# A change to a kernel

A Trainium2 kernel in raw Bass. Each change is traced through the code before it is run; then its result is given, and at the end why.

## The inputs

The reference program's inputs, by name, type and shape:

~~~text
L0_attn_hidden_states: float32 [8, 256, 256]
L0_attn_wq: float32 [256, 2048]
L0_attn_wk: float32 [256, 512]
L0_attn_wv: float32 [256, 512]
L0_attn_wo: float32 [2048, 256]
L0_attn_query_scale: float32 [128]
L0_attn_key_scale: float32 [128]
L0_ffn_Wg: float32 [8, 256, 256]
L0_ffn_Wu: float32 [8, 256, 256]
L0_ffn_Wd: float32 [8, 256, 256]
L0_ffn_Ga: float32 [2, 256, 64]
L0_ffn_Gb: float32 [2, 64, 256]
L0_ffn_Ua: float32 [2, 256, 64]
L0_ffn_Ub: float32 [2, 64, 256]
L0_ffn_Da: float32 [2, 256, 64]
L0_ffn_Db: float32 [2, 64, 256]
L0_ffn_Wr: float32 [256, 8]
L0_ffn_temperature: float32 [1]
L0_c: float32 [8, 256]
L0_wmod: float32 [256, 1536]
~~~

## The kernel

This version passes the check below. Parts that the changes do not touch are left out, as marked.

~~~python
from contextlib import ExitStack
import numpy as np
import concourse.bass as bass
from concourse import mybir
F32 = mybir.dt.float32
F32R = mybir.dt.float32r
ALU = mybir.AluOpType
ACT = mybir.ActivationFunctionType
AX_X = mybir.AxisListType.X
P = 128
B, S, E = 8, 256, 256
H, KV, D = 16, 4, 128
# ... lines 13 to 16 left out
TT = S // P
KT = E // P
NT = B * TT
SLOTS = H // 2
QKV = (2 * KV + H) * D
CHUNK = 512
CHUNKS = QKV // CHUNK
CENTER = 1.0 / np.e
LOWER, UPPER = 0.5 - float(np.log(4.0 / 3.0)), 0.5
SCALE = 1.0 / float(np.sqrt(D)) / CAP
ORDER = (NL, NL + 1, *range(NL), *range(NL + 2, NE))
LOW = {e: n for e, n in enumerate(ORDER) if n < NL}
# ... lines 29 to 47 stand in the diff
FIRST_OF = {e: min(m for m, tile in enumerate(TILES) if tile[0] == e) for e in range(NE)}
LAST_OF = {e: max(m for m, tile in enumerate(TILES) if tile[0] == e) for e in range(NE)}
SLOT_UP = {59: [0], 60: [1], 61: [2], 62: [3], 63: [4], 64: [5, 6], 65: [7]}
# ... lines 51 to 58 stand in the diff
SLOT_ROUTE |= {ROUTE_FROM[LATE - 1] + at: [(LATE - 1, n) for n in pieces] for at, pieces in
               {0: (0,), 2: (1, 2), 4: (3, 4), 5: (5, 6), 6: (7, 8), 7: (9, 10), 8: (11, 12)}.items()}
LATE_ROUTE = {2 * NEXT + 3: [0], 2 * NEXT + 4: [1, 2], 2 * NEXT + 5: [3, 4], 2 * NEXT + 6: [5, 6, 7], 2 * NEXT + 7: [8, 9, 10, 11, 12]}
LATE_ROUTE_EXP = {NEXT + 2: 0, NEXT + 3: 1}
LOW_STEPS = {NEXT + 1: [0, 1], NEXT + 2: [2], NEXT + 4: [3], NEXT + 5: [4, 5]}
EXPERT_STEPS = {FIRST_OF[e] - 2: [(e, 0), (e, 1), (e, 2)] for e in range(3, NE)}
EXPERT_STEPS |= {FIRST_OF[2] - 2: [(2, 0), (2, 1)], FIRST_OF[2] - 1: [(2, 2)]}
# ... lines 66 to 73 stand in the diff
    b, i = divmod(s, SLOTS)
    first = [(0, p) for p in FIRST_PROJ.get(s, ())]
    return first + [(b + later, p) for later, p in SLOT_PROJ[i] if 0 < b + later < B]
def turns_of(s):
# ... lines 78 to 83 stand in the diff
def second(s, place):
    b, i = divmod(s, SLOTS)
    return b - 1 if i == place and 1 <= b < B else None
def turn_list():
    order = [(("h", 0), 0)]
    for s in range(FIRST, LAST + 1):
# ... lines 90 to 108 left out
def last_with(kind, n):
    return max((g for g in range(n) if kind(g) == kind(n)), default=None)
def down_before(d):
    m, half = divmod(d, 2)
    return max((2 * w + half for w in range(m) if TILES[w][1] == TILES[m][1]), default=None)
def build(nc, a, out):
# ... lines 115 to 118 left out
    def sb(name, shape, dt=F32):
        offset = at[0]
        at[0] += -(-4 * int(np.prod(shape[1:])) // 32) * 32
        return place(name, shape, dt, offset)
    def ps(name, shape):
        return ctx.enter_context(nc.psum_tensor(name, shape, F32))
    def sem(name):
        return ctx.enter_context(nc.semaphore(name))
    with ctx:
# ... lines 128 to 130 left out
        powers = sb("powers", [P, 18])
# ... lines 132 to 141 left out
        kcol = sb("kcol", [P, 1])
        stats2 = sb("stats2", [P, TT, 6])
        stats = sb("stats", [P, TT, 6])
        mv = sb("mv", [P, TT, 2])
# ... lines 146 to 155 stand in the diff
        cT = sb("cT", [P, KT, B])
        scT = sb("scT", [P, KT, B])
        wo_at = at[0]
        wo_hi = sb("wo_hi", [P, H, E], F32R)
# ... lines 160 to 162 left out
        for par in (1, 0):
# ... lines 164 to 166 left out
            vaug[par] = sb(f"vaug{par}", [P, TT, KV, D + 1])
# ... lines 168 to 173 left out
        probs = sb("probs", [P, 2, 2 * 2 * S])
        o_rows = sb("o_rows", [P, TT, 2, D])
# ... lines 176 to 183 left out
        prod = sb("prod", [P, 2, 2, 4, D])
        rows_at = at[0]
        rows = sb("rows", [P, RING, 4, D])
        sq_at = at[0]
        sq = sb("sq", [P, 2, 4, D])
        h_hi = sb("h_hi", [P, KT, S], F32R)
        h_lo = sb("h_lo", [P, KT, S], F32R)
        cs_at = at[0]
        cs = sb("cs", [P, TT, 2, D])
# ... lines 193 to 218 left out
        def raw_w(c):
            kind, n = LOADS[c]
            return raw_p[:, n] if kind == "w" else raw_o[:, n % RAW_RING]
        wmod_sb = x_all[:, TT:TT + 6 * KT, :].rearrange("p (k j) e -> p k (j e)", k=KT)
        grow, gabs, gsgn, gfin = (spare[0:B, n, :] for n in range(4))
        gates_dram = nc.dram_tensor("gate_rows_dram", (B, 2 * E), F32, kind="Internal").ap()
        ps_proj = ps("ps_proj", [P, 2, 512])
        ps_turn = ps("ps_turn", [P, 2, 512])
        ps_s = ps("ps_s", [P, 2, 512])
        ps_o = ps("ps_o", [P, 512])
        ps_y = ps("ps_y", [P, 512])
        ps_g = [ps_proj[:, 0, :], ps_s[:, 0, :]]
        ps_u = [ps_proj[:, 1, :], ps_s[:, 1, :]]
        ps_d = [ps_turn[:, 1, :], ps_o[:]]
        x_in = [sem("x_first"), sem("x_rest")]
        raw_in = [sem(f"raw_in{n}") for n in range(len(LOADS))]
        expert_in = [sem("expert_in0"), sem("expert_in1")]
# ... lines 236 to 241 stand in the diff
        low_in = sem("low_in")
        out_done = sem("out_done")
        silu_c = sem("silu_c")
        mod_cols = sem("mod_cols")
# ... lines 246 to 264 left out
        proj_ready = sem("proj_ready")
        square_ready = sem("square_ready")
        summed = sem("summed")
        rotated = sem("rotated")
# ... lines 269 to 274 stand in the diff
        v_ready = sem("v_ready")
        k_hi = sem("k_hi")
        k_split = sem("k_split")
        q_hi = sem("q_hi")
# ... lines 279 to 330 left out
        def _(sp):
# ... lines 332 to 352 left out
            def gate(b):
                sp.dma_start(gates_a[:, b % 2, :], gates_dram[b, 0:E].unsqueeze(0).broadcast_to([P, E])).then_inc(gates_in[b % 2], 16)
# ... lines 355 to 363 left out
            sp.wait_ge(h2_split, 1 + max(BATCH_OF_H2.index(b) for b in (4, 5)))
# ... lines 365 to 372 left out
            sp.dma_start(gates_b[:], gates_dram[:, E:2 * E].unsqueeze(0).broadcast_to([P, B, E])).then_inc(gates_b_in, 16)
# ... lines 374 to 384 left out
        def _(pe):
            def three(dst, hi, lo, w_h, w_l, first, last):
                pe.matmul(dst, hi, w_h, start=first, stop=False, skip_group_check=True)
                pe.matmul(dst, hi, w_l, start=False, stop=False, skip_group_check=True)
                return pe.matmul(dst, lo, w_h, start=False, stop=last, skip_group_check=True)
            def modulation_columns(dst, blocks):
                for j, block_of in enumerate(blocks):
                    for et in range(KT):
                        for k in range(KT):
                            at = block_of * E + et * P
                            mm = pe.matmul(dst[:, (2 * j + et) * B:(2 * j + et + 1) * B], wmod_sb[:, k, at:at + P],
                                           scT[:, k, :], start=(j == 0 and et == 0 and k == 0), stop=(k == KT - 1),
                                           skip_group_check=True)
                mm.then_inc(mod_cols, 1)
            def bank_free(n, bank):
# ... lines 400 to 402 left out
                kind, *of = key
                if kind == "h":
                    pe.wait_ge(h_split, of[0] + 1)
                elif kind == "h2":
                    pe.wait_ge(h2_mod, 2 * of[0] + 2)
                elif kind == "l":
                    pe.wait_ge(logits_read, of[0] + 1)
                elif kind == "o":
# ... lines 411 to 413 left out
                else:
                    pe.wait_ge(q_split, NQ * of[0] + of[1] - TT + 1)
# ... lines 416 to 425 left out
            def turn_rows(b, r):
                bank = bank_of(("r", b, r))
                bank_free(TURN[("r", b, r)], bank)
                pe.wait_ge(rows_ready, NR * b + r + 1)
                for i in range(4):
                    mm = pe.transpose(ps_turn[:, bank, i * P:(i + 1) * P], rows[:, (NR * b + r) % RING, i, :], ident[:])
                mm.then_inc(rope_turned, 1)
            def turn_o(s):
                bank = bank_of(("o", s))
                bank_free(TURN[("o", s)], bank)
                pe.wait_ge(o_rows_ready, TT * s + TT)
                for t in range(TT):
                    for h in range(2):
# ... lines 439 to 452 stand in the diff
                    pe.wait_ge(w_lo_done, LOADS.index(("w", c)) + 1)
                for k in range(KT):
                    mm = three(ps_proj[:, u % 2, :], h_hi[:, k, t * P:(t + 1) * P], h_lo[:, k, t * P:(t + 1) * P],
                               w_hi[:, c, k, :], w_lo[:, c, k, :], k == 0, k == KT - 1)
                mm.then_inc(proj_ready, 1)
            def scores(s):
                b, i = divmod(s, SLOTS)
                g, pair = divmod(i, 2)
                pe.wait_ge(q_split, NQ * b + 2 + 2 * g)
# ... lines 462 to 464 left out
                for t in range(TT):
                    q = slice(2 * pair, 2 * pair + 2)
                    mm = three(ps_s[:, t, :], kT_hi[b % 2][:, t, g, :], kT_lo[b % 2][:, t, g, :],
# ... lines 468 to 470 left out
            def weighted(s, t):
                b, i = divmod(s, SLOTS)
# ... lines 473 to 475 left out
                if i == 0:
                    pe.wait_ge(v_ready, TT * b + TT)
                if s == 0 and t == 0:
                    pe.wait_ge(mod_ready, 4)
                for h in range(2):
                    for k in range(TT):
                        at = (2 * k + h) * S + t * P
                        mm = pe.matmul(ps_o[:, h * (D + 1):(h + 1) * (D + 1)], probs[:, s % 2, at:at + P],
                                       vaug[b % 2][:, k, i // 2, :], start=(h == 0 and k == 0), stop=(k == TT - 1),
                                       skip_group_check=True)
                mm.then_inc(pv_ready, 1)
            def out_proj(s):
                b, pair = divmod(s, SLOTS)
# ... lines 489 to 491 left out
                if b == 0:
                    pe.wait_ge(w_lo_done, LOADS.index(("o", pair // 2)) + 1)
# ... lines 494 to 508 left out
            def router_logits(b):
# ... lines 510 to 513 left out
                for t in range(TT):
                    for k in range(KT):
                        mm = pe.matmul(ps_turn[:, bank, t * NE:(t + 1) * NE], h2f[b][:, k, t * P:(t + 1) * P], wr[:, k, :],
                                       start=(t == 0 and k == 0), stop=(k == KT - 1), skip_group_check=True)
                mm.then_inc(logits_ready, 1)
            def up(g):
                m, f = divmod(g, 2)
# ... lines 521 to 523 left out
                if e == 0:
                    pe.wait_ge(h2_split, 1 + max(BATCH_OF_H2.index(b) for b in (2 * n, 2 * n + 1)))
                pair = up_pair(g)
                if (was := last_with(up_pair, g)) is not None:
                    pe.wait_ge(mid_done, was + 1)
                elif pair == 0:
                    pe.wait_ge(rotated, NR * B)
# ... lines 531 to 537 left out
            def down(d):
                m, half = divmod(d, 2)
# ... lines 540 to 543 left out
                if (was := last_with(down_bank, d)) is not None:
                    pe.wait_ge(acc_done, 2 * was + 2)
# ... lines 546 to 561 left out
            def low_rank(i):
                e, m3 = divmod(i, 3)
# ... lines 564 to 570 left out
                for k in range(KT):
                    mm = pe.matmul((ps_y[:], ps_turn[:, 0, :])[i % 2][:, k * F:(k + 1) * F], lowA[:, e, m3, k * P:(k + 1) * P],
                                   lowB[:, e, m3, :], start=(k == 0), stop=True, skip_group_check=True)
                mm.then_inc(low_ready, 1)
            def slot(s):
                units, turns = units_of(s), turns_of(s)
# ... lines 577 to 580 left out
                if live(s - 1):
                    weighted(s - 1, 0)
                for bb, p in units[:1]:
                    project(bb, p)
                for g in SLOT_UP.get(s, ())[:1]:
# ... lines 586 to 596 stand in the diff
                if (b2 := second(s, 6)) is not None:
                    turn_h2(b2)
                if (b2 := second(s, 7)) is not None:
                    router_logits(b2)
# ... lines 601 to 603 left out
                    out_proj(s - 2)
                for g in SLOT_UP.get(s, ())[1:]:
                    up(g)
            def keep_busy(count):
# ... lines 608 to 614 stand in the diff
            turn_h(0)
            keep_busy(6)
            slot(FIRST)
            keep_busy(4)
            slot(FIRST + 1)
            pe.wait_ge(wmod_in[1], 16)
            modulation_columns(ps_o[:], (3, 4))
            for j, block_of in enumerate((2, 5)):
                for k in range(KT):
                    mm = pe.matmul(ps_y[0:B, j * E:(j + 1) * E], scT[:, k, :],
                                   wmod_sb[:, k, block_of * E:(block_of + 1) * E],
                                   start=(j == 0 and k == 0), stop=(k == KT - 1), skip_group_check=True)
            mm.then_inc(mod_rows, 1)
            for s in range(FIRST + 2, LAST + 1):
                if s <= 0:
                    keep_busy(4)
# ... lines 631 to 643 left out
            down(2 * len(TILES) - 1)
        @block.scalar
        def _(act):
            act.dma_start(cT[:], a["cT"]).then_inc(c_in, 16)
# ... lines 648 to 653 stand in the diff
                kind, n = LOADS[c]
                dst = w_hi[:, n] if kind == "w" else wo_hi[:, 4 * n:4 * n + 4, :].rearrange("p (k h) e -> p k (h e)", k=KT)
                act.wait_ge(raw_in[c], 16)
                if c >= CHUNKS:
                    act.wait_ge(w_lo_done, CHUNKS)
                act.activation(dst, raw_w(c), ACT.Copy).then_inc(w_hi_done, 1)
# ... lines 660 to 681 left out
            def h_head(b):
                act.wait_ge(h_mod, 2 * b + 2)
                if b:
                    act.wait_ge(proj_ready, NP * b)
                act.activation(h_hi[:].rearrange("p k s -> p (k s)"), ps_turn[:, bank_of(("h", b)), :], ACT.Copy).then_inc(h_hi_done, 1)
# ... lines 687 to 694 stand in the diff
                        act.wait_ge(prologue_done, 3)
# ... lines 696 to 704 stand in the diff
                act.wait_ge(rope_turned, NR * b + r + 1)
                if b == 0:
                    act.wait_ge(prologue_done, 1)
                if b >= 2:
                    act.wait_ge(scores_ready, SLOTS * (b - 1))
                act.activation(kT_hi[b % 2][:, r], ps_turn[:, bank, :].rearrange("p (h q) -> p h q", h=KV), ACT.Copy,
                               scale=kcol[:, 0:1]).then_inc(k_hi, 1)
            def q_head(b, r):
                kind, g, t = ROT[r]
                bank = bank_of(("r", b, r))
                act.wait_ge(rope_turned, NR * b + r + 1)
                if (group := 4 * b + g) >= 2:
                    act.wait_ge(scores_ready, 2 * group - 2)
                act.activation(qT_hi[g % 2][:, :, t * P:(t + 1) * P], ps_turn[:, bank, :].rearrange("p (h q) -> p h q", h=4),
                               ACT.Copy).then_inc(q_hi, 1)
            def turned(b, r):
                if ROT[r][0] == "k":
                    k_head(b, r)
                else:
                    q_head(b, r)
            def soft(s):
# ... lines 726 to 732 stand in the diff
            def expo(s):
                act.wait_ge(tanh_done, TT * s + TT)
                if s >= 2:
                    act.wait_ge(pv_ready, TT * (s - 1))
                act.activation(probs[:, s % 2, :], ps_s[:].rearrange("p k n -> p (k n)"), ACT.Exp, scale=CAP).then_inc(exp_done, 1)
            def o_head(s):
                bank = bank_of(("o", s))
                act.wait_ge(o_turned, s + 1)
                act.activation(oT_hi[:].rearrange("p t h q -> p (t h q)"), ps_turn[:, bank, :], ACT.Copy).then_inc(o_hi, 1)
            def modulate2(b):
                bank = bank_of(("h2", b))
                act.wait_ge(h2_turned, b + 1)
                if b == 0:
                    act.wait_ge(mod_ready, 4)
                for k in range(KT):
                    act.activation(h2f[b][:, k, :], ps_turn[:, bank, k * S:(k + 1) * S], ACT.Identity,
# ... lines 749 to 755 stand in the diff
                if e in LOW:
                    act.wait_ge(we_added, 3 * LOW[e] + m3 + 1)
                else:
                    act.wait_ge(expert_in[e % 2], 16 * (e // 2 + 1))
                if e == 0:
                    act.wait_ge(pv_ready, TT * SLOTS * (B - 1))
                elif e == 1:
                    act.wait_ge(proj_ready, NP * B)
# ... lines 764 to 767 left out
                act.activation(we_hi[e % 2][:, sl, :], raw_e[:, e % 2, sl, :], ACT.Copy).then_inc(we_hi_done, 1)
# ... lines 769 to 777 left out
            def mid_head(g):
                m, f = divmod(g, 2)
# ... lines 780 to 782 left out
                act.activation(mid_hi[:, m % 2, f, :], mid[:, f, :], ACT.Copy, scale=0.5 if g < SMOOTH else 1.0).then_inc(mid_hi_done, 1)
# ... lines 784 to 791 left out
            def slot(s):
                units, turns = units_of(s), turns_of(s)
                if live(s):
                    soft(s)
                if live(s - 2):
                    o_head(s - 2)
                if live(s):
# ... lines 799 to 809 stand in the diff
                if s % SLOTS == 1 and 0 <= s < ALL - SLOTS:
                    norm_rows(s // SLOTS + 1)
                if (b2 := second(s, 4)) is not None:
                    second_rows(b2)
# ... lines 814 to 816 left out
                if (b2 := second(s, 6)) is not None:
                    modulate2(b2)
                for b2 in SLOT_H2.get(s, ()):
                    h2_head(b2)
                for e, m3 in SLOT_EXPERT.get(s, ()):
                    split_e(e, m3)
# ... lines 823 to 829 stand in the diff
                    gate_of(g)
                    mid_head(g)
            def columns(n, src):
                cols = src[:, 0:4 * B].rearrange("p (j b) -> p b j", b=B)
                act.wait_ge(mod_cols, n + 1)
                act.activation(modc[:, :, 4 * n:4 * n + 2], cols[:, :, 0:2], ACT.Copy).then_inc(mod_ready, 1)
                act.activation(modc[:, :, 4 * n + 2:4 * n + 4], cols[:, :, 2:4], ACT.Copy, bias=1.0).then_inc(mod_ready, 1)
            columns(0, ps_s[:, 0, :])
            act.wait_ge(mod_ready, 2)
# ... lines 839 to 844 stand in the diff
            act.wait_ge(mod_rows, 1)
            act.activation(grow, ps_y[0:B, :], ACT.Copy).then_inc(gate_rows, 1)
            for s in range(FIRST + 2, LAST + 1):
                slot(s)
# ... lines 849 to 864 left out
        def _(dve):
            def norm_stats(b):
                dve.wait_ge(x_in[0] if b == 0 else x_in[1], 16)
                if b:
                    dve.wait_ge(ln_rstd, b)
                for t in range(TT):
                    dve.bn_stats(stats[:, t, :], x_all[:, TT * b + t, :]).then_inc(ln_dve, 1)
                dve.wait_ge(ln_dve, 4 * b + 2)
                if b:
                    dve.wait_ge(ln_done, 2 * b)
                for t in range(TT):
                    dve.bn_aggr(mv[:, t, :], stats[:, t, :]).then_inc(ln_dve, 1)
# ... lines 877 to 881 left out
            def head_w(c):
                kind, n = LOADS[c]
                dve.wait_ge(raw_in[c], 16)
                dve.tensor_copy(w_hi[:, n], raw_w(c)).then_inc(w_first, 1)
            def split_w(c):
                kind, n = LOADS[c]
                lo, hi = (w_lo[:, n], w_hi[:, n]) if kind == "w" else (
                    v[:, 4 * n:4 * n + 4, :].rearrange("p (k h) e -> p k (h e)", k=KT) for v in (wo_lo, wo_hi))
                dve.wait_ge(w_hi_done, c) if c else dve.wait_ge(w_first, 1)
                dve.tensor_tensor(lo, raw_w(c), hi, ALU.subtract).then_inc(w_lo_done, 1)
            def h_tail(b):
                dve.wait_ge(h_hi_done, b + 1)
# ... lines 894 to 924 stand in the diff
                src = ps_turn[:, bank, :].rearrange("p (h q) -> p h q", h=4)
                if kind == "k":
                    dve.wait_ge(k_hi, TT * b + r + 1)
                    dve.scalar_tensor_tensor(kT_lo[b % 2][:, r], src, kcol[:, 0:1], kT_hi[b % 2][:, r],
                                             ALU.mult, ALU.subtract).then_inc(k_split, 1)
                else:
                    q = slice(t * P, (t + 1) * P)
                    dve.wait_ge(q_hi, NQ * b + r - TT + 1)
                    dve.tensor_tensor(qT_lo[g % 2][:, :, q], src, qT_hi[g % 2][:, :, q], ALU.subtract).then_inc(q_split, 1)
            def normalise(s, t):
                o = ps_o[:, 0:2 * (D + 1)].rearrange("p (h d) -> p h d", h=2)
                dve.wait_ge(pv_ready, TT * s + t + 1)
                dve.reciprocal(rden[:, t, :], o[:, :, D]).then_inc(rden_done, 1)
# ... lines 938 to 940 left out
                dve.tensor_tensor(o_rows[:, t], o[:, :, 0:D], rden[:, t, :].unsqueeze(2).broadcast_to([P, 2, D]),
# ... lines 942 to 947 left out
            def residual(b):
                dve.wait_ge(gates_in[b % 2], 16 * (b // 2 + 1))
                dve.wait_ge(y_ready, b + 1)
                ga = gates_a[:, b % 2, :].unsqueeze(1).broadcast_to([P, TT, E])
# ... lines 952 to 954 left out
                dve.tensor_tensor(xb, y, xb, ALU.add).then_inc(x_updated, 1)
# ... lines 956 to 963 left out
            def gate_values():
# ... lines 965 to 968 left out
                dve.tensor_scalar(gsgn, gsgn, -1.0, None, ALU.add).then_inc(gate_rows, 1)
# ... lines 970 to 976 left out
            def h2_tail(b):
                cols = slice(b % 2 * S, (b % 2 + 1) * S)
                dve.wait_ge(h2_hi_done, 1 + BATCH_OF_H2.index(b))
                dve.tensor_tensor(h2_lo[b // 2][:, :, cols], h2f[b][:], h2_hi[b // 2][:, :, cols], ALU.subtract).then_inc(h2_split, 1)
            def fold(i):
                low, m3 = divmod(i, 3)
# ... lines 983 to 986 left out
                dve.tensor_tensor(raw_e[:, e % 2, sl, :], (ps_y[:], ps_turn[:, 0, :])[i % 2].rearrange("p (k f) -> p k f", k=2),
                                  raw_e[:, e % 2, sl, :], ALU.add).then_inc(we_added, 1)
# ... lines 989 to 992 left out
            def product(g):
# ... lines 994 to 998 left out
                if g < SMOOTH:
                    dve.scalar_tensor_tensor(mid[:, f, :], silu[:, f, :], 1.0, ps_g[pair], ALU.add, ALU.mult).then_inc(smooth_done, 1)
# ... lines 1001 to 1004 left out
            def mid_tail(g):
                m, f = divmod(g, 2)
# ... lines 1007 to 1012 left out
            def accumulate(d):
                m, half = divmod(d, 2)
# ... lines 1015 to 1022 left out
                for t in range(2):
# ... lines 1024 to 1026 left out
                    if e == NE - 1:
# ... lines 1028 to 1031 left out
                        if n == LATE:
                            dve.wait_ge(acc_done, 2 * d + t + 1)
                            dve.tensor_tensor(acc[n][:, at_t, :], acc[n][:, at_t, :], part[:, half, t, :], ALU.add).then_inc(last_add, 1)
                    elif (was := down_before(d)) is None:
                        dve.tensor_scalar(acc[n][:, at_t, :], src, w, None, ALU.mult).then_inc(acc_done, 1)
                    else:
                        dve.wait_ge(acc_done, 2 * was + t + 1)
                        dve.scalar_tensor_tensor(acc[n][:, at_t, :], src, w, acc[n][:, at_t, :], ALU.mult, ALU.add).then_inc(acc_done, 1)
            count = [0]
            def route(g, piece):
# ... lines 1042 to 1047 left out
                def per_tile(v):
                    return r_s[:, v, :].unsqueeze(2).broadcast_to([P, 4, NE])
                fb_j = r_fb[:].unsqueeze(2).broadcast_to([P, 4, NE, NE])
                fb_e = r_fb[:].unsqueeze(3).broadcast_to([P, 4, NE, NE])
                if piece == 0:
                    dve.wait_ge(small_in, 48)
                    dve.wait_ge(logits_read, 2 * g + 2)
                    step(dve.reciprocal(r_s[:, 0, 0:1], temp[:]))
                    step(dve.tensor_scalar(r_a[:], logits, r_s[:, 0, 0:1], -80.0, ALU.mult, ALU.max))
                elif piece == 1:
                    dve.wait_ge(router_act, 3 * g + 1)
                    step(dve.tensor_scalar(r_c[:], r_b[:], 1.0, None, ALU.add))
                    step(dve.reciprocal(r_a[:], r_c[:]))
                    step(dve.tensor_scalar(r_b[:], r_a[:], -CENTER, None, ALU.add))
# ... lines 1062 to 1065 left out
                elif piece == 3:
                    dve.wait_ge(router_act, 3 * g + 3)
                    step(dve.tensor_tensor(r_b[:], r_w[:], wf, ALU.mult))
                    step(dve.tensor_reduce(r_s[:, 1, :], r_b[:], AX_X, ALU.add))
# ... lines 1070 to 1076 left out
                elif piece == 6:
                    step(dve.tensor_tensor(eq[:], eq[:], tri[:].unsqueeze(1).broadcast_to([P, 4, NE, NE]), ALU.mult))
                elif piece == 7:
                    step(dve.tensor_tensor(gt[:], gt[:], eq[:], ALU.add))
                elif piece == 8:
                    step(dve.tensor_reduce(r_a[:], gt[:], AX_X, ALU.add))
                    step(dve.scalar_tensor_tensor(r_c[:], r_a[:], 1.5, r_fb[:], ALU.is_lt, ALU.mult))
                elif piece == 9:
                    step(dve.tensor_reduce(r_s[:, 3, :], r_c[:], AX_X, ALU.add))
                    step(dve.tensor_scalar(r_s[:, 4, :], r_s[:, 3, :], 1e-8, None, ALU.max))
                    step(dve.reciprocal(r_s[:, 5, :], r_s[:, 4, :]))
                elif piece == 10:
                    step(dve.tensor_tensor(r_s[:, 6, :], r_s[:, 5, :], r_s[:, 2, :], ALU.mult))
                    step(dve.tensor_tensor(r_a[:], r_c[:], per_tile(6), ALU.mult))
                    step(dve.tensor_tensor(r_c[:], r_a[:], r_b[:], ALU.add))
                elif piece == 11:
                    step(dve.tensor_reduce(r_s[:, 1, :], r_c[:], AX_X, ALU.add))
                    step(dve.tensor_scalar(r_s[:, 3, :], r_s[:, 1, :], 1e-8, None, ALU.max))
                else:
                    step(dve.reciprocal(r_s[:, 4, :], r_s[:, 3, :]))
                    step(dve.tensor_tensor(wf, r_c[:], per_tile(4), ALU.mult))
            def slot(s, pending):
                b, i = divmod(s, SLOTS)
                units, turns = units_of(s), turns_of(s)
                if i == 2 and 1 <= b <= B:
# ... lines 1102 to 1126 stand in the diff
                if turns_h(s):
                    h_tail(b + 1)
                if i == 2 and 1 <= b <= B:
                    statistics(b - 1)
                if i == 3 and b >= 1:
# ... lines 1132 to 1137 stand in the diff
                    if (e, m3) in ((0, 0), (0, 1)):
                        split_first(m3)
                for b2 in SLOT_H2.get(s, ()):
                    h2_tail(b2)
# ... lines 1142 to 1149 left out
            norm_stats(0)
# ... lines 1151 to 1153 left out
            dve.memset(vaug[0][:, :, :, D:D + 1], 1.0).then_inc(prologue_done, 1)
            dve.memset(vaug[1][:, :, :, D:D + 1], 1.0).then_inc(prologue_done, 1)
            head_w(0)
            split_w(0)
            h_tail(0)
            split_w(1)
            pending = []
            for s in range(FIRST, LAST + 1):
# ... lines 1162 to 1190 left out
        def _(pool):
            def inv_std(b):
                pool.wait_ge(ln_dve, 4 * b + 4)
                if b:
                    pool.wait_ge(ln_done, 2 * b)
                pool.tensor_tensor(veps[:], mv[:, :, 1], powers[:, 8:8 + TT], ALU.add).then_inc(veps_done, 1)
                pool.wait_ge(veps_done, b + 1)
                if b == 0:
                    pool.tensor_tensor(rstd[:], veps[:], powers[:, 4:4 + TT], ALU.pow).then_inc(ln_rstd, 1)
                    return
                pool.tensor_tensor(minus[:], mv[:, :, 0], powers[:, 16:16 + TT], ALU.mult).then_inc(ln_minus, 1)
                pool.tensor_tensor(rstd[:], veps[:], powers[:, 4:4 + TT], ALU.pow).then_inc(ln_pow, 1)
                pool.wait_ge(ln_minus, b)
                pool.wait_ge(ln_pow, b)
                pool.tensor_tensor(shift[:], minus[:], rstd[:], ALU.mult).then_inc(ln_rstd, 1)
            def inv_std2(b):
                of = slice(TT * b, TT * b + TT)
                pool.wait_ge(x2_aggr, TT * b + TT)
                pool.tensor_tensor(veps2[:, of], mv2[:, of, 1], powers[:, 8:8 + TT], ALU.add).then_inc(ln2_veps, 1)
                pool.wait_ge(ln2_veps, b + 1)
                pool.tensor_tensor(shift2[:, of], mv2[:, of, 0], powers[:, 16:16 + TT], ALU.mult).then_inc(ln2_minus, 1)
                pool.tensor_tensor(rstd2[:, of], veps2[:, of], powers[:, 4:4 + TT], ALU.pow).then_inc(ln2_pow, 1)
                pool.wait_ge(ln2_minus, b + 1)
# ... lines 1214 to 1246 stand in the diff
                pool.wait_ge(exp_done, s + 1)
                late, early = cross[0][:, :, P:S], cross[1][:, :, 0:P]
                pool.affine_select(late, late, pattern=[[0, 2], [-1, P]], base=0, channel_multiplier=1,
                                   compare_op=ALU.is_ge, fill=zero).then_inc(masked, 1)
# ... lines 1251 to 1257 left out
            def last_part(n):
                for half in range(2):
# ... lines 1260 to 1263 left out
                    pool.tensor_tensor(acc[n][:, sl, :], acc[n][:, sl, :], part[:, half], ALU.add).then_inc(final_add, 1)
            def rest_of_output(n):
# ... lines 1266 to 1268 left out
                for half in range(2):
                    sl = slice(2 * half, 2 * half + 2)
                    gb = gates_b[:, 2 * n + half, :].unsqueeze(1).broadcast_to([P, TT, E])
                    pool.tensor_tensor(acc[n][:, sl, :], acc[n][:, sl, :], gb, ALU.mult).then_inc(base_mul, 1)
                    pool.wait_ge(base_mul, 2 * n + half + 1)
                    pool.tensor_tensor(acc[n][:, sl, :], acc[n][:, sl, :], x_all[:, 4 * n + 2 * half:4 * n + 2 * half + 2, :],
                                       ALU.add).then_inc(base_done, 1)
# ... lines 1276 to 1294 stand in the diff
                return units[1:]
            pool.memset(probs[:, 0, 0:P], 0.0).then_inc(zeroed, 1)
            zero = pool.to_reg(0.0)
            pool.wait_ge(powers_in, 16)
            inv_std(0)
            pending = []
            for s in range(FIRST, LAST + 1):
# ... lines 1302 to 1311 left out
def tables():
    half = D // 2
# ... lines 1314 to 1318 left out
    powers = np.empty((P, 16 + TT), np.float32)
    powers[:, :4], powers[:, 4:8], powers[:, 8:12], powers[:, 12:16], powers[:, 16:] = 0.5, -0.5, LN_EPS, EPS, -1.0
    number = np.array(ORDER)
    tri = np.ascontiguousarray(np.broadcast_to((number[None, :] < number[:, None]).astype(np.float32), (P, NE, NE)))
    return {
        "cs": np.ascontiguousarray(np.stack([cos, sin], axis=1).reshape(TT, P, 2, D).transpose(1, 0, 2, 3)),
        "powers": powers, "tri": tri, "ident": np.eye(P, dtype=np.float32),
    }
def kernel(**inputs):
# ... lines 1328 to 1336 left out
    arrays = {
# ... lines 1338 to 1347 left out
        "temp": np.broadcast_to(v["ffn_temperature"].reshape(1, 1), (P, 1)),
# ... lines 1349 to 1352 left out
    aps = {n[3:]: nc.dram_tensor(n, x.shape, mybir.dt.from_np(x.dtype), kind="ExternalInput").ap() for n, x in arrays.items()}
    out = nc.dram_tensor("out", (P, NT, E), F32, kind="ExternalOutput").ap()
# ... lines 1355 to 1357 left out
~~~

## The check

Each version is built for the chip and then run in the instruction-level simulator with its race detector on. The run must end, and the outputs must be finite and agree with the reference within bounds. A version can fail by a data race, a semaphore race, a deadlock, NaN or inf, wrong values, a read of memory that it has not written, or a refusal by the build. The simulator fills memory that was never written with NaN and refuses most reads of bytes that still belong to an earlier tile.

## Change 1, to the kernel above

~~~diff
--- before.py
+++ after.py
@@ -29,19 +29,23 @@
 WK, WQ, WV = 0, (1, 2, 4, 5), 3
 PROJ = [("k", 0, 0), ("k", 0, 1), ("q", 0, 0), ("q", 0, 1), ("v", 0, 0), ("q", 1, 0),
         ("q", 1, 1), ("v", 0, 1), ("q", 2, 0), ("q", 2, 1), ("q", 3, 0), ("q", 3, 1)]
+PROJ_FIRST = [("k", 0, 0), ("k", 0, 1), ("q", 0, 0), ("q", 0, 1), ("v", 0, 0), ("v", 0, 1),
+              ("q", 1, 0), ("q", 1, 1), ("q", 2, 0), ("q", 2, 1), ("q", 3, 0), ("q", 3, 1)]
 NP = len(PROJ)
 ROT = [u for u in PROJ if u[0] != "v"]
 NR = len(ROT)
 NQ = NR - TT
 RING = 4
+NORMS = 4
 SLOT_PROJ = [[(0, 8)], [(0, 9), (0, 10)], [(0, 11)], [(1, 0), (1, 1)], [(1, 2)], [(1, 3), (1, 4)], [(1, 5)], [(1, 6), (1, 7)]]
 SLOT_TURN = [[(0, 5)], [(0, 6)], [(0, 7)], [(0, 8), (0, 9)], [(1, 0)], [(1, 1), (1, 2)], [(1, 3)], [(1, 4)]]
 ALL = B * SLOTS
 FIRST, LAST = -3, ALL + 1
 FIRST_PROJ = {-3: (0, 1), -2: (2, 3), -1: (4, 5), 0: (6, 7), 1: (8, 9), 2: (10, 11)}
-FIRST_TURN = {-2: (0, 1), -1: (2, 3), 0: (4,), 1: (5,), 2: (6, 7), 3: (8, 9)}
+FIRST_TURN = {-2: (0, 1), -1: (2, 3), 1: (4, 5), 2: (6, 7), 3: (8, 9)}
+FIRST_NORM = [2, 3, 0, 1]
 LOADS = [("w", 0), ("w", 1), ("w", 3), ("w", 2), ("w", 4), ("w", 5), ("o", 0), ("o", 1), ("o", 2), ("o", 3)]
-SLOT_SPLIT = {-3: [2], -2: [3], -1: [4], 0: [5], 1: [6], 3: [7], 5: [8], 7: [9]}
+SLOT_SPLIT = {-3: [2], -2: [3], -1: [4], 1: [5], 2: [6], 3: [7], 5: [8], 7: [9]}
 RAW_RING = 3
 LATE = NT // 4 - 1
 TILES = [(e, n) for e in range(2) for n in range(LATE)] + [(0, LATE), (1, LATE)] + [(e, n) for e in range(2, NE) for n in range(NT // 4)]
@@ -51,8 +55,9 @@
 SLOT_DOWN = {61: [0], 62: [1], 63: [2], 64: [3], 65: [4, 5]}
 NEXT = 4
 SMOOTH = 14
-SLOT_H2 = {56: [0], 57: [1], 59: [2, 4], 60: [3, 5], 63: [6]}
-SLOT_EXPERT = {57: [(0, 0)], 58: [(0, 1)], 60: [(0, 2)], 62: [(1, 0), (1, 1)], 63: [(1, 2)]}
+SLOT_H2 = {52: [0], 53: [1], 55: [2], 56: [3], 59: [4], 60: [5], 63: [6]}
+H2_AFTER = [2, 4, 7, 8]
+SLOT_EXPERT = {57: [(0, 0), (0, 1)], 60: [(0, 2)], 62: [(1, 0), (1, 1)], 63: [(1, 2)]}
 ROUTE_FROM = {g: 16 * g + 24 for g in range(LATE)}
 SLOT_ROUTE = {ROUTE_FROM[g] + at: [(g, n)] for g in range(LATE - 1) for n, at in enumerate((0, 2, 3, 5, 6, 7, 8, 9, 10, 11, 12, 13, 14))}
 SLOT_ROUTE_EXP = {ROUTE_FROM[g] + at: (g, n) for g in range(LATE) for n, at in enumerate((1, 3 if g == LATE - 1 else 4))}
@@ -66,8 +71,12 @@
 STEPS = 27
 BATCH_OF_H2 = [b for s in sorted(SLOT_H2) for b in SLOT_H2[s]] + [B - 1]
 SHARED = 60
-def rot_of(p):
-    return ROT.index(PROJ[p])
+def unit(b, p):
+    return PROJ[p] if b else PROJ_FIRST[p]
+def rot_of(b, p):
+    return ROT.index(unit(b, p))
+def norm_at(n):
+    return FIRST_NORM.index(n) if n < len(FIRST_NORM) else n
 def live(s):
     return 0 <= s < ALL
 def units_of(s):
@@ -78,6 +87,8 @@
     b, i = divmod(s, SLOTS)
     first = [(0, r) for r in FIRST_TURN.get(s, ())]
     return first + [(b + later, r) for later, r in SLOT_TURN[i] if 0 < b + later < B]
+def ahead(s):
+    return 2 if s == 1 else 1
 def turns_h(s):
     b, i = divmod(s, SLOTS)
     return i == 2 and 0 <= b < B - 1
@@ -146,10 +157,10 @@
         first = sb("first", [P, 4, TT])
         veps, rstd, minus, shift = (first[:, n, :] for n in range(4))
         shift2 = sb("shift2", [P, NT])
-        ssq = sb("ssq", [P, 2, 4])
-        root = sb("root", [P, 2, 4])
-        roote = sb("roote", [P, 2, 4])
-        rnorm = sb("rnorm", [P, 2, 4])
+        ssq = sb("ssq", [P, NORMS, 4])
+        root = sb("root", [P, NORMS, 4])
+        roote = sb("roote", [P, NORMS, 4])
+        rnorm = sb("rnorm", [P, NORMS, 4])
         knorm = sb("knorm", [P, 2, TT, 4])
         rden = sb("rden", [P, TT, 2])
         qks = sb("qks", [P, 2])
@@ -236,6 +247,7 @@
         wmod_in = [sem("wmod_first"), sem("wmod_rest")]
         ident_in = sem("ident_in")
         zeroed = sem("zeroed")
+        zeros_rounded = sem("zeros_rounded")
         powers_in = sem("powers_in")
         cs_in = sem("cs_in")
         qks_in = sem("qks_in")
@@ -269,6 +281,7 @@
         root_ready = sem("root_ready")
         eps_added = sem("eps_added")
         rnorm_ready = sem("rnorm_ready")
+        knorm_ready = sem("knorm_ready")
         rot_sum = sem("rot_sum")
         rows_ready = sem("rows_ready")
         rope_turned = sem("rope_turned")
@@ -439,14 +452,16 @@
                         mm = pe.transpose(ps_turn[:, bank, (2 * t + h) * P:(2 * t + h + 1) * P], o_rows[:, t, h, :], ident[:])
                 mm.then_inc(o_turned, 1)
             def project(b, p):
-                kind, g, t = PROJ[p]
+                kind, g, t = unit(b, p)
                 u = NP * b + p
                 if u >= 2:
                     b2, p2 = divmod(u - 2, NP)
-                    if PROJ[p2][0] == "v":
-                        pe.wait_ge(v_ready, TT * b2 + PROJ[p2][2] + 1)
+                    if unit(b2, p2)[0] == "v":
+                        pe.wait_ge(v_ready, TT * b2 + unit(b2, p2)[2] + 1)
                     else:
-                        pe.wait_ge(rotated, NR * b2 + rot_of(p2) + 1)
+                        pe.wait_ge(rotated, NR * b2 + rot_of(b2, p2) + 1)
+                        if (b2, unit(b2, p2)[0]) == (0, "k"):
+                            pe.wait_ge(square_ready, rot_of(b2, p2) + 1)
                 pe.wait_ge(h_split, b + 1)
                 c = WK if kind == "k" else WV if kind == "v" else WQ[g]
                 if b == 0:
@@ -586,11 +601,11 @@
                     up(g)
                 if live(s - 1):
                     weighted(s - 1, 1)
-                for bb, r in turns[:1]:
+                for bb, r in turns[:ahead(s)]:
                     turn_rows(bb, r)
                 for bb, p in units[1:]:
                     project(bb, p)
-                for bb, r in turns[1:]:
+                for bb, r in turns[ahead(s):]:
                     turn_rows(bb, r)
                 if turns_h(s):
                     turn_h(s // SLOTS + 1)
@@ -608,7 +623,10 @@
                 for _ in range(count):
                     pe.matmul(ps_s[:, 1, 0:P], probs[:, 0, 0:P], probs[:, 0, 0:P], start=True, stop=True, skip_group_check=True)
             pe.wait_ge(zeroed, 1)
-            keep_busy(12)
+            keep_busy(8)
+            pe.wait_ge(zeros_rounded, 1)
+            for n in [P] * 12 + [P // 2] * 12:
+                pe.matmul(ps_s[:, 1, 0:n], h_hi[:, 0, 0:P], h_hi[:, 0, 0:n], start=True, stop=True, skip_group_check=True)
             pe.wait_ge(silu_c, 1)
             pe.wait_ge(wmod_in[0], 16)
             modulation_columns(ps_s[:, 0, :], (0, 1))
@@ -648,6 +666,8 @@
             act.dma_start(powers[:], a["powers"]).then_inc(powers_in, 16)
             act.dma_start(ident[:], a["ident"]).then_inc(ident_in, 16)
             act.dma_start(qks[:], a["qks"]).then_inc(qks_in, 16)
+            act.wait_ge(zeroed, 1)
+            act.activation(h_hi[:, 0, 0:P], probs[:, 0, 0:P], ACT.Copy).then_inc(zeros_rounded, 1)
             act.wait_ge(c_in, 16)
             act.activation(scT[:], cT[:], ACT.Silu).then_inc(silu_c, 1)
             def split_w(c):
@@ -687,8 +707,8 @@
             def square(b, p):
                 u = NP * b + p
                 act.wait_ge(proj_ready, u + 1)
-                if PROJ[p][0] == "v":
-                    t = PROJ[p][2]
+                if unit(b, p)[0] == "v":
+                    t = unit(b, p)[2]
                     if b >= 2:
                         act.wait_ge(pv_ready, TT * SLOTS * (b - 1))
                     if b == 0:
@@ -696,9 +716,19 @@
                     act.activation(vaug[b % 2][:, t, :, 0:D], ps_proj[:, u % 2, :].rearrange("p (h d) -> p h d", h=KV),
                                    ACT.Copy).then_inc(v_ready, 1)
                 else:
-                    n = NR * b + rot_of(p)
-                    if n >= 2:
-                        act.wait_ge(summed, n - 1)
+                    n = NR * b + rot_of(b, p)
+                    if b == 0:
+                        if unit(b, p)[0] == "k":
+                            act.wait_ge(rotated, n + 1)
+                        if n >= NORMS:
+                            act.wait_ge(root_ready, norm_at(n - NORMS) + 1)
+                        for h in range(4):
+                            squared = act.activation(sq[:, n % 2, h, :], ps_proj[:, u % 2, h * D:(h + 1) * D], ACT.Square,
+                                                     accum_out=ssq[:, n % NORMS, h:h + 1])
+                        squared.then_inc(square_ready, 1)
+                        return
+                    if n >= NR + 2:
+                        act.wait_ge(summed, n - 1 - NR)
                     act.activation(sq[:, n % 2].rearrange("p h d -> p (h d)"), ps_proj[:, u % 2, :], ACT.Square).then_inc(square_ready, 1)
             def k_head(b, r):
                 bank = bank_of(("r", b, r))
@@ -726,7 +756,7 @@
                 b, i = divmod(s, SLOTS)
                 act.wait_ge(scores_ready, s + 1)
                 if i == 0:
-                    act.wait_ge(rnorm_ready, NR * b + TT)
+                    act.wait_ge(knorm_ready, TT * b + TT)
                 for t in range(TT):
                     act.activation(ps_s[:, t, :], ps_s[:, t, :], ACT.Tanh,
                                    scale=knorm[:, b % 2, t, i // 2:i // 2 + 1]).then_inc(tanh_done, 1)
@@ -749,7 +779,7 @@
                                    bias=modc[:, b, 4 + k:5 + k], scale=modc[:, b, 6 + k:7 + k]).then_inc(h2_mod, 1)
             def h2_head(b):
                 act.wait_ge(h2_mod, 2 * b + 2)
-                act.wait_ge(proj_ready, NP * (B - 1) + 8)
+                act.wait_ge(proj_ready, NP * (B - 1) + H2_AFTER[b // 2])
                 act.activation(h2_hi[b // 2][:, :, b % 2 * S:(b % 2 + 1) * S], h2f[b][:], ACT.Copy).then_inc(h2_hi_done, 1)
             def split_e(e, m3):
                 sl = slice(2 * m3, 2 * m3 + 2)
@@ -799,11 +829,11 @@
                     expo(s)
                 for bb, p in units[:1]:
                     square(bb, p)
-                for bb, r in turns[:1]:
+                for bb, r in turns[:ahead(s)]:
                     turned(bb, r)
                 for bb, p in units[1:]:
                     square(bb, p)
-                for bb, r in turns[1:]:
+                for bb, r in turns[ahead(s):]:
                     turned(bb, r)
                 for g in SLOT_UP.get(s, ())[:1]:
                     gate_of(g)
@@ -823,7 +853,8 @@
                 for g in SLOT_UP.get(s, ())[:1]:
                     mid_head(g)
                 for c in SLOT_SPLIT.get(s, ()):
-                    split_w(c)
+                    if s > FIRST:
+                        split_w(c)
                 if s in SLOT_ROUTE_EXP:
                     route(*SLOT_ROUTE_EXP[s])
                 for g in SLOT_UP.get(s, ())[1:]:
@@ -839,6 +870,7 @@
             modulate(0)
             h_head(0)
             split_w(1)
+            split_w(2)
             slot(FIRST)
             slot(FIRST + 1)
             columns(1, ps_o[:])
@@ -894,31 +926,34 @@
                 dve.tensor_tensor(h_lo[:].rearrange("p k s -> p (k s)"), ps_turn[:, bank_of(("h", b)), :],
                                   h_hi[:].rearrange("p k s -> p (k s)"), ALU.subtract).then_inc(h_split, 1)
             def rotate(b, p):
-                if PROJ[p][0] == "v":
+                if unit(b, p)[0] == "v":
                     return
-                n = NR * b + rot_of(p)
-                t = PROJ[p][2]
+                n = NR * b + rot_of(b, p)
+                t = unit(b, p)[2]
                 src = ps_proj[:, (NP * b + p) % 2, :].rearrange("p (h d) -> p h d", h=4).unsqueeze(1).broadcast_to([P, 2, 4, D])
                 if b == 0:
                     dve.wait_ge(cs_in, 16)
-                dve.wait_ge(square_ready, n + 1)
-                if n >= 2:
-                    dve.wait_ge(root_ready, n - 1)
-                dve.tensor_reduce(ssq[:, n % 2, :], sq[:, n % 2], AX_X, ALU.add).then_inc(summed, 1)
+                if (b, unit(b, p)[0]) == (0, "k"):
+                    dve.wait_ge(proj_ready, p + 1)
+                else:
+                    dve.wait_ge(square_ready, n + 1)
+                if b:
+                    dve.wait_ge(root_ready, norm_at(n - NORMS) + 1)
+                    dve.tensor_reduce(ssq[:, n % NORMS, :], sq[:, n % 2], AX_X, ALU.add).then_inc(summed, 1)
                 if n >= 2:
                     dve.wait_ge(rows_ready, n - 1)
                 dve.tensor_tensor(prod[:, n % 2], src, cs[:, t].unsqueeze(2).broadcast_to([P, 2, 4, D]), ALU.mult).then_inc(rotated, 1)
             def inverse(b, p):
-                if PROJ[p][0] == "v":
+                if unit(b, p)[0] == "v":
                     return
-                n = NR * b + rot_of(p)
-                dve.wait_ge(eps_added, n + 1)
-                if PROJ[p][0] == "k":
+                n = NR * b + rot_of(b, p)
+                dve.wait_ge(eps_added, norm_at(n) + 1)
+                if unit(b, p)[0] == "k":
                     if b >= 2:
                         dve.wait_ge(tanh_done, TT * SLOTS * (b - 1))
-                    dve.reciprocal(knorm[:, b % 2, PROJ[p][2], :], roote[:, n % 2, :]).then_inc(rnorm_ready, 1)
-                else:
-                    dve.reciprocal(rnorm[:, n % 2, :], roote[:, n % 2, :]).then_inc(rnorm_ready, 1)
+                    dve.reciprocal(knorm[:, b % 2, unit(b, p)[2], :], roote[:, n % NORMS, :]).then_inc(knorm_ready, 1)
+                else:
+                    dve.reciprocal(rnorm[:, n % NORMS, :], roote[:, n % NORMS, :]).then_inc(rnorm_ready, 1)
             def turned_tail(b, r):
                 kind, g, t = ROT[r]
                 bank = bank_of(("r", b, r))
@@ -1102,25 +1137,33 @@
                     residual(b - 1)
                 if live(s - 1):
                     normalise(s - 1, 0)
+                if s == 1:
+                    norm_stats(1)
                 if live(s - 2):
                     o_tail(s - 2)
                 for bb, p in pending:
-                    inverse(bb, p)
+                    if s > FIRST + 1:
+                        inverse(bb, p)
                 for g, piece in SLOT_ROUTE.get(s, ()):
                     route(g, piece)
                 if live(s - 1):
                     normalise(s - 1, 1)
                 for bb, p in units[:1]:
                     rotate(bb, p)
-                for bb, r in turns[:1]:
-                    turned_tail(bb, r)
+                for bb, r in turns[:ahead(s)]:
+                    if s > FIRST + 1:
+                        turned_tail(bb, r)
                 for bb, p in units[:1]:
-                    inverse(bb, p)
+                    if s > FIRST:
+                        inverse(bb, p)
                 for bb, p in units[1:]:
                     rotate(bb, p)
-                for bb, r in turns[1:]:
+                if s == FIRST + 1:
+                    for bb, r in turns[:1]:
+                        turned_tail(bb, r)
+                for bb, r in turns[ahead(s):]:
                     turned_tail(bb, r)
-                if i == 0 and 0 <= b < B - 1:
+                if i == 0 and 0 < b < B - 1:
                     norm_stats(b + 1)
                 if (b2 := second(s, 7)) is not None:
                     read_logits(b2)
@@ -1132,6 +1175,9 @@
                     aggregate(b - 1)
                 for c in SLOT_SPLIT.get(s, ()):
                     split_w(c)
+                if s == FIRST + 2:
+                    for p in range(TT):
+                        inverse(0, p)
                 for g in SLOT_UP.get(s, ())[:1]:
                     product(g)
                 for e, m3 in SLOT_EXPERT.get(s, ()):
@@ -1214,33 +1260,40 @@
                 pool.wait_ge(ln2_pow, b + 1)
                 pool.tensor_tensor(shift2[:, of], shift2[:, of], rstd2[:, of], ALU.mult).then_inc(ln2_rstd, 1)
             def norm_of(b, p):
-                if PROJ[p][0] == "v":
+                if unit(b, p)[0] == "v":
                     return
-                n = NR * b + rot_of(p)
-                pool.wait_ge(summed, n + 1)
-                if n >= 2:
-                    pool.wait_ge(rnorm_ready, n - 1)
-                pool.tensor_tensor(root[:, n % 2, :], ssq[:, n % 2, :], powers[:, 0:4], ALU.pow).then_inc(root_ready, 1)
-                pool.wait_ge(root_ready, n + 1)
-                pool.tensor_tensor(roote[:, n % 2, :], root[:, n % 2, :], powers[:, 12:16], ALU.add).then_inc(eps_added, 1)
+                n = NR * b + rot_of(b, p)
+                if b == 0:
+                    pool.wait_ge(square_ready, n + 1)
+                else:
+                    pool.wait_ge(summed, n + 1 - NR)
+                if n >= NORMS:
+                    was, r = divmod(n - NORMS, NR)
+                    if ROT[r][0] == "k":
+                        pool.wait_ge(knorm_ready, TT * was + r + 1)
+                    else:
+                        pool.wait_ge(rnorm_ready, NQ * was + r - TT + 1)
+                pool.tensor_tensor(root[:, n % NORMS, :], ssq[:, n % NORMS, :], powers[:, 0:4], ALU.pow).then_inc(root_ready, 1)
+                pool.wait_ge(root_ready, norm_at(n) + 1)
+                pool.tensor_tensor(roote[:, n % NORMS, :], root[:, n % NORMS, :], powers[:, 12:16], ALU.add).then_inc(eps_added, 1)
             def unit_rows(b, p):
-                if PROJ[p][0] == "v":
+                if unit(b, p)[0] == "v":
                     return
-                n = NR * b + rot_of(p)
+                n = NR * b + rot_of(b, p)
                 turned = prod[:, n % 2, 1].rearrange("p h (a d) -> p h a d", a=2)[:, :, ::-1, :]
                 whole = prod[:, n % 2, 0].rearrange("p h (a d) -> p h a d", a=2)
                 pool.wait_ge(rotated, n + 1)
-                if PROJ[p][0] == "k":
+                if unit(b, p)[0] == "k":
                     if n >= RING:
                         pool.wait_ge(rope_turned, n + 1 - RING)
                     pool.tensor_tensor(rows[:, n % RING].rearrange("p h (a d) -> p h a d", a=2), whole, turned, ALU.add).then_inc(rows_ready, 1)
                     return
                 pool.tensor_tensor(whole, whole, turned, ALU.add).then_inc(rot_sum, 1)
-                pool.wait_ge(rot_sum, NQ * b + rot_of(p) - TT + 1)
-                pool.wait_ge(rnorm_ready, n + 1)
+                pool.wait_ge(rot_sum, NQ * b + rot_of(b, p) - TT + 1)
+                pool.wait_ge(rnorm_ready, NQ * b + rot_of(b, p) - TT + 1)
                 if n >= RING:
                     pool.wait_ge(rope_turned, n + 1 - RING)
-                pool.tensor_tensor(rows[:, n % RING], prod[:, n % 2, 0], rnorm[:, n % 2, :].unsqueeze(2).broadcast_to([P, 4, D]),
+                pool.tensor_tensor(rows[:, n % RING], prod[:, n % 2, 0], rnorm[:, n % NORMS, :].unsqueeze(2).broadcast_to([P, 4, D]),
                                    ALU.mult).then_inc(rows_ready, 1)
             def apply_mask(s):
                 cross = [probs[:, s % 2, at:at + 2 * S].rearrange("p (h q) -> p h q", h=2) for at in (0, 2 * S)]
@@ -1276,19 +1329,26 @@
             def slot(s, pending):
                 b, i = divmod(s, SLOTS)
                 units = units_of(s)
-                if i == 1 and 0 <= b < B - 1:
+                if i == 1 and 0 < b < B - 1:
                     inv_std(b + 1)
                 if (b2 := second(s, 4)) is not None:
                     inv_std2(b2)
                 for bb, p in pending:
                     unit_rows(bb, p)
+                if s == FIRST + 2:
+                    for p in range(TT):
+                        norm_of(0, p)
                 if live(s):
                     apply_mask(s)
                 for bb, p in units[:1]:
-                    norm_of(bb, p)
+                    if s > FIRST:
+                        norm_of(bb, p)
                     unit_rows(bb, p)
+                if s == 1:
+                    inv_std(1)
                 for bb, p in units[1:]:
-                    norm_of(bb, p)
+                    if s > FIRST:
+                        norm_of(bb, p)
                 for e, m3 in SLOT_EXPERT.get(s, ()):
                     if (e, m3) not in ((0, 0), (0, 1)):
                         split_e(e, m3)
~~~

### Trace

**Step 1, the hunks.**
- Tables: `PROJ_FIRST`, `NORMS = 4`, `FIRST_TURN`, `FIRST_NORM`, `SLOT_SPLIT` (loads 5 and 6 one slot later).
- `SLOT_H2`, `H2_AFTER`, `SLOT_EXPERT`: times of the `h2_hi` writes and of expert 0's splits.
- Helpers `unit`, `rot_of(b, p)`, `norm_at`, `ahead`.
- `ssq`, `root`, `roote`, `rnorm`: two slots become four.
- Semaphores `zeros_rounded`, `knorm_ready`.
- PE: `project` waits, turn order, warm-up on `h_hi`.
- ACT: zeros into `h_hi`, early `split_w(2)`, `square` with `accum_out`, `soft` and `h2_head` waits.
- DVE: `rotate`, `inverse`, slot order, `norm_stats(1)` at slot 1.
- Pool: `norm_of`, `unit_rows`, slot order, `inv_std(1)` at slot 1.

**Step 2, batch 0 numbering.** `ROT` stays k0, k1, q00, q01, q10, ..., so `NR` = 10 and `NQ` = 8. With `PROJ_FIRST`, p = 0..3 gives n = 0..3, p = 4, 5 are v, and p = 6..11 gives n = 4..9. Slots take p pairs from -3 to 2. Every engine uses `unit(b, p)`, so ACT, DVE and Pool see the same sequence.

**Step 3, weights.** p = 4 needs load 2, split by DVE in slot -3. g = 1 (load 3) is split at -2 and used at 0. g = 2 (load 4) is split at -1 and used at 1. g = 3 (load 5) is now split at 1 and used at 2. Load 6 is split at 2, and `out_proj(0)` comes at the end of PE slot 2. Does DVE's split wait for something PE does after `out_proj`? DVE's earlier work in slot 2 needs the projections and turns, which PE issues before it. ACT's `w_lo_done >= 6` for load 6 is met by load 5 in slot 1. ACT makes heads 1, then 2 before `slot(FIRST)`, and `if s > FIRST` removes the duplicate, so `w_hi_done` counts still match c.

**Step 4, zeros in `h_hi`.** Who writes those bytes before PE reads them? ACT waits `zeroed`, copies exactly `probs[:, 0, 0:P]` to `h_hi[:, 0, 0:P]`, and PE waits `zeros_rounded`. Widths 128 and 64 stay inside what was written, with an F32R output. Can `h_head(0)` overwrite while PE reads? ACT first does `columns(0, ...)`, waiting `mod_cols >= 1`, from a later PE matmul. The Trainium skill's TensorE page says matmuls complete in program order, so those reads are over.

**Step 5, PSUM bank of k.** For batch 0 k, DVE's `rotate` waits `proj_ready >= p + 1` and not `square_ready`. Could ACT read the same bank together with it? `square` waits `rotated >= n + 1` for k, so ACT follows DVE. For q the order is reversed, through `square_ready`. Reuse: u = 2 waits `rotated >= 1` and `square_ready >= 1`; u = 3 waits 2 and 2. u = 4 and 5 replace q tiles; `rotated >= 3` and `>= 4` already imply their squares. u = 6 and 7 wait `v_ready >= 1` and `>= 2`. Both readers are covered.

**Step 6, order of norms.** Pool runs slot -3: rows 0. Slot -2: rows 1, norm 2, rows 2, norm 3. Slot -1: rows 3, norms 0 and 1. That is exactly `FIRST_NORM`, giving `root_ready` 1, 2, 3, 4 to n = 2, 3, 0, 1. DVE inverts 2 in slot -2, 3 as pending in slot -1, then 0 and 1, waiting `eps_added` 1, 2, 3, 4. Then n = 4, 5 follow with 5 and 6.

**Step 7, ring reuse.** `ssq` n = 4 waits `root_ready >= 3`, the reader of n = 0; n = 5 waits 4; n = 6 waits `norm_at(2) + 1` = 1, which is indeed n = 2's read. At n = 10 DVE waits 7, norm 6. `roote`: n = 4 waits `knorm_ready >= 1`, n = 6 `rnorm_ready >= 1`, n = 10 `rnorm_ready >= 5` (q values 2..6), n = 14 `knorm_ready >= 3`. The last unit, n = 79, has was = 7, r = 5 and waits `rnorm_ready >= 60` = 7·8 + 4, which is right. `rnorm` n is overwritten only after `rotate(n)` saw `rows_ready >= n - 1`, past reader n - 4.

**Step 8, `accum_out`.** Four ACTIVATEs write four `ssq` columns, and only the last increments. Can Pool read an earlier column too soon? ScalarE's queue is strict FIFO by the Trainium skill, and all four are equally small ops of one engine, but no page states outright that its completions cover predecessors. This is the weakest ordering. Each writes [P, 1] from fp32, which the ACTIVATE accumulator output permits. `sq` has no batch 0 reader; batch 1's n = 12 waits `summed >= 1`, the n = 10 reduction, so the offset `NR` is right.

**Step 9, slots -3 to -1 for deadlock.** PE project 0 → DVE rotate 0 → ACT square 0; Pool rows 0 → turn 0. In slot -2 DVE needs square 2, then `eps_added >= 1`; Pool norm 2 needs `square_ready >= 3`, from ACT. Rotate 3 needs `rows_ready >= 2` (before norm 2 on Pool) and square 3; PE project 3 needs `rotated >= 2` and turn 0. ACT's `k_head` for turn 0 precedes square 3, and it does not need DVE's tail. DVE then does both tails. Slot -1: rows 3 needs `rnorm_ready >= 2`, the first thing DVE does there. No cycle appears.

**Step 10, slots 0 to 3.** Slot 0: `soft(0)` needs `knorm_ready >= 2`, from slot -1. Slot 1: PE turns 4 and 5 before project 9; row 5 is Pool's pending unit and needs `rnorm_ready >= 4`, DVE's pending inverse before rotate. PE, ACT and DVE use `ahead(s)` = 2, so ACT reaches both heads before square 9, and DVE both tails before rotate 9. Scores 2 needs `q_split >= 4`, from those tails. Pool row 6 needs `rope_turned >= 3`, already met. Row 8 in slot 2 needs 5, met in slot 1; row 10 in slot 3 needs 7, turn 6 of slot 2. `norm_stats(1)` and `inv_std(1)` both run once, before `turns_h(2)`; the `0 < b` guards drop the old copies.

**Step 11, `h2_hi`.** Batch 7 p = 0, 1 use weight 0, p = 2, 3 weight 1, p = 5, 6 weight 2, p = 4, 7 weight 3. `H2_AFTER` 2, 4, 7, 8 equals the last readers if `h2_hi[n]` lies on chunk n; the placement lines are left out. Slots 52, 55, 59, 63 come after those projections (51, 53, 55, 55). `BATCH_OF_H2` becomes 0..7, and its indices are recomputed everywhere. Expert split (0, 1) at slot 57 still waits `pv_ready >= 112`, reached in slot 56.

**Step 12, space.** Four tensors grow by 32 bytes each, 128 in all; the total cannot be formed.

**Step 13, weighing.** No certain fault was found. The riskiest new access is Pool's read of `ssq` after four ACTIVATEs, closed by `squared.then_inc(square_ready, 1)` on a FIFO engine; next is the unseen `h2_hi` placement, matched by `H2_AFTER`. The forecast is a pass.

Verdict before the run: it passes the check (chance of passing: 82 in 100).

### Result

The version passed the check. It also gave the right result on a Trainium2 chip.

## Why change 1 passed

A near version failed with a data race:

~~~text
PsumBankConflict: PSUM bank conflict (core 0): Activation READ(ps_proj) and the earlier DVE READ(ps_proj) both use PSUM bank 0, partitions 0-31, and nothing orders them: the earlier instruction is DVE instruction #14 and engine Activation is only synchronized with DVE instructions through #12.
Prior Instruction I-7908 : DVE TensorTensor wait:S[proj_ready]>=1 out=[dt.float32@prod_102_set:[[2048, 128], [1, 1024]]] in=[dt.float32@ps_proj_set:[[1024, 128], [0, 2], [1, 512]], dt.float32@cs_107_set:[[512, 128], [128, 2], [0, 4], [1, 128]]] op=AluOpType.mult  update:S[rotated]++1
[cut]
~~~

From that version to this one:

~~~diff
--- before.py
+++ after.py
@@ -461,5 +461,5 @@
                     else:
                         pe.wait_ge(rotated, NR * b2 + rot_of(b2, p2) + 1)
-                        if b2 == 0:
+                        if (b2, unit(b2, p2)[0]) == (0, "k"):
                             pe.wait_ge(square_ready, rot_of(b2, p2) + 1)
                 pe.wait_ge(h_split, b + 1)
@@ -719,4 +719,6 @@
                     n = NR * b + rot_of(b, p)
                     if b == 0:
+                        if unit(b, p)[0] == "k":
+                            act.wait_ge(rotated, n + 1)
                         if n >= NORMS:
                             act.wait_ge(root_ready, norm_at(n - NORMS) + 1)
@@ -932,8 +934,9 @@
                 if b == 0:
                     dve.wait_ge(cs_in, 16)
-                if b == 0:
+                if (b, unit(b, p)[0]) == (0, "k"):
                     dve.wait_ge(proj_ready, p + 1)
                 else:
                     dve.wait_ge(square_ready, n + 1)
+                if b:
                     dve.wait_ge(root_ready, norm_at(n - NORMS) + 1)
                     dve.tensor_reduce(ssq[:, n % NORMS, :], sq[:, n % 2], AX_X, ALU.add).then_inc(summed, 1)
~~~

The easiest place to break is `ps_proj` in batch 0. DVE's `rotate` and ACT's `square` both read the same projection tile there, and k tiles no longer make DVE wait for `square_ready`.

The near version had DVE wait for `proj_ready` in place of `square_ready` for every batch 0 tile, and batch 0's `square` of a k or q tile had no wait on DVE. Its message shows that: the DVE TensorTensor with `wait:S[proj_ready]>=1` is `rotate(0, 0)`. An Activation read of bank 0 is ordered only through DVE #12, while the rotate is #14. The message does not name the Activation instruction; `square(0, 0)` is likely.

This version orders each pair one way. For k, `act.wait_ge(rotated, n + 1)` puts ACT after DVE. For q, `dve.wait_ge(square_ready, n + 1)` puts DVE after ACT. There is no cycle, because a k rotate needs no square.

Tile reuse is also covered. A k tile is released by both `rotated` and `square_ready`. A q tile needs only `rotated`, because its rotate has already waited for the square.

The deciding rule comes from the message: two engines reading one PSUM bank and the same partitions must be ordered. The Trainium skill's PSUM page agrees, counting ScalarE-read against VectorE-read as a collision that raises an error and mostly returns wrong data.

The trace in hindsight. The forecast was right. Step 5 decided it, finding the order for k and the reverse order for q. The recounts agree: n = 79 waits `rnorm_ready >= 60`, n = 14 waits `knorm_ready >= 3`, and `FIRST_NORM` matches Pool's order 2, 3, 0, 1. Step 13 ranked the four accumulating ACTIVATEs above the shared bank, though the bank is what the near version broke. Step 8 left open whether the last ACTIVATE's increment covers the earlier `ssq` columns. The checker accepted that order, and the one reported chip run gave the right result, which is not proof for every timing. Step 11 rested on the left-out placement of `h2_hi`, and step 12 on a space total that could not be formed; the pass settles both for this build.

To carry over. When a wait between two engines that both read one PSUM tile is dropped to start one of them sooner, check that each tile kind still has an order in one direction, reads against reads included, and that the tile's release covers the later reader.
